# A change to a kernel

A Trainium2 kernel in raw Bass. Each change is traced through the code before it is run; then its result is given, and at the end why.

## The inputs

From the reference program:

~~~python
kernel_name = 'mk_hybrid_d1_jaxref_r8_2a3c00'
~~~

The reference program's inputs, by name, type and shape:

~~~text
L0_attn_a_x: float32 [8, 512, 128]
L0_attn_a_w_qkv: float32 [384, 128]
L0_attn_a_w_proj: float32 [128, 128]
L0_attn_a_b_proj: float32 [128]
L0_attn_b_W_in: float32 [772, 128]
L0_attn_b_conv_w: float32 [512, 4]
L0_attn_b_conv_b: float32 [512]
L0_attn_b_dt_bias: float32 [4]
L0_attn_b_A_log: float32 [4]
L0_attn_b_D: float32 [4]
L0_attn_b_norm_w: float32 [256]
L0_attn_b_W_out: float32 [128, 256]
L0_ffn_scale: float32 [128]
L0_ffn_gate_w: float32 [16, 128]
L0_ffn_gate_b: float32 [16]
L0_ffn_mlp1_w: float32 [16, 256, 128]
L0_ffn_mlp1_b: float32 [16, 256]
L0_ffn_mlp2_w: float32 [16, 128, 128]
L0_ffn_mlp2_b: float32 [16, 128]
~~~

## The kernel

This version passes the check below. Parts that the changes do not touch are left out, as marked.

~~~python
from contextlib import ExitStack
import numpy as np
# ... lines 3 to 8 stand in the diff
AX = mybir.AxisListType
P = 128
NB = 8
SEQ = 512
NT = SEQ // P
D = 128
NE = 16
TOPK = 4
I = 128
HEAD = 8
LN_EPS = 1e-5
ALPHA = 1.702
LIMIT = 7.0
CONV_W = 4
NH = 4
HD = 64
DI = NH * HD
NJ = 4
PARTS = 3
PSTEP = 32
LOWEST = -3.0e38
PE_TILES = (0, 1)
DVE_TILES = (2, 3)
def build(nc, x, w_qkv, w_proj, b_proj, W_in, conv_w, conv_b, dt_bias, A_log, Dskip, norm_w, W_out,
          ffn_scale, gate_w, gate_b, mlp1_w, mlp1_b, mlp2_w, mlp2_b, out):
    with ExitStack() as ctx:
        def sb(name, shape, dt=F32):
            return ctx.enter_context(nc.sbuf_tensor(name, shape, dt))
# ... lines 37 to 43 stand in the diff
        ones = sb("ones", [P, P])
        zeros = sb("zeros", [P, P])
        upto = sb("upto", [P, P])
        after = sb("after", [P, P])
        pick = sb("pick", [PARTS * PSTEP, NE, P], BF16)
        eps4 = sb("eps4", [P, NT])
        mhalf4 = sb("mhalf4", [P, NT])
        limit_col = sb("limit_col", [P, 1])
        top_col = sb("top_col", [P, 1])
        qkv_rows = sb("qkv_rows", [P, 3, D])
        proj_rows = sb("proj_rows", [P, D])
        gate_rows = sb("gate_rows", [NE, D])
        vec_row = sb("vec_row", [1, 160])
        scale_col = sb("scale_col", [P, 1])
        w1_rows = sb("w1_rows", [P, NE, D])
        w2_rows = sb("w2_rows", [P, NE, I])
        b1_rows = sb("b1_rows", [NE, 2 * I])
        b2_rows = sb("b2_rows", [PARTS * PSTEP, D])
        a_qk = sb("a_qk", [P, D])
# ... lines 63 to 70 stand in the diff
        ln1_st = sb("ln1_st", [P, NT, 6])
        ln1_mv = sb("ln1_mv", [P, NT, 2])
        ln1_ve = sb("ln1_ve", [P, NT])
# ... lines 74 to 87 stand in the diff
        n2 = sb("n2", [P, NT, D])
        t0 = sb("t0", [P, NT, D])
        tT = sb("tT", [P, SEQ])
        logits = sb("logits", [P, NT, NE + TOPK])
        replaced = sb("replaced", [P, NT, NE + TOPK])
        top8 = sb("top8", [P, NT, 8])
# ... lines 94 to 106 stand in the diff
        cols = sb("cols", [P, NJ + 2])
        conv_bias, norm_col = cols[:, 0:NJ], cols[:, NJ:]
        tapT = sb("tapT", [P, len(PE_TILES), CONV_W, P])
        bcT = sb("bcT", [P, len(DVE_TILES), P])
        zT = sb("zT", [P, DI])
        dtT = sb("dtT", [P, NH])
# ... lines 113 to 141 stand in the diff
        x_first = sem("x_first")
        x_rest = sem("x_rest")
        w_attn = sem("w_attn")
        w_ffn = sem("w_ffn")
        consts = sem("consts")
        prep_ps = sem("prep_ps")
# ... lines 148 to 153 stand in the diff
        gate_dve = sem("gate_dve")
        gate_act = sem("gate_act")
        N_CONST = 17
        VB, VG, VDT, VA, VD = 0, D, D + NE, D + NE + NH, D + NE + 2 * NH
        VEND = VD + NH
        b_proj_all = vecs[:, VB:VB + D]
        gate_b_all = vecs[:, VG:VG + NE]
        S1 = {n: sem("attn_" + n) for n in (
            "stats", "aggr", "rstd", "xn", "xnT_ps", "xnT", "q_ps", "q", "v_ps", "v", "scores", "max", "probs",
# ... lines 163 to 173 stand in the diff
        M = {n: sem("ssm_" + n) for n in (
            "stats", "aggr", "rstd", "xn", "uT_ps", "uT", "cv_ps", "tap", "conv", "xs", "z_ps", "zs", "dt_ps", "dt_x",
            "dt_m", "dt_u", "log", "dt", "a", "dk_ps", "decay", "ramp", "cb_ps", "cb", "xb_ps", "xb", "seg_ps", "segs",
            "gram", "end", "xw", "st_ps", "state_d", "state", "y_ps", "y_off", "y", "g", "sq", "rms", "gn", "gT_ps",
            "gT", "o_ps", "x")}
        w_ssm = sem("w_ssm")
        taps_ready = sem("taps_ready")
        prep3_ps = sem("prep3_ps")
        prep3_sb = sem("prep3_sb")
        block = ctx.enter_context(nc.Block())
        PREP3 = 9
        PH = len(PE_TILES)
        def wait(eng, s, value):
            if isinstance(value, int) and value <= 0:
                return
            eng.wait_ge(s, value)
        def skew(eng, step, count=NB):
# ... lines 191 to 200 left out
        def _(eng):
            eng.dma_start(X[:, 0, :, :], x[0].rearrange("(p r) d -> p r d", r=NT)).then_inc(x_first, 16)
# ... lines 203 to 205 left out
            for at, src in ((VB, b_proj), (VG, gate_b), (VDT, dt_bias), (VA, A_log), (VD, Dskip)):
                eng.dma_start(vec_row[0:1, at:at + src.shape[0]], src.rearrange("(a n) -> a n", a=1)).then_inc(w_attn, 16)
            eng.dma_start(scale_col[:, :], ffn_scale.rearrange("(p a) -> p a", a=1)).then_inc(w_attn, 16)
            eng.dma_start(X[:, 1:NB, :, :], x[1:NB].rearrange("b (p r) d -> p b r d", r=NT)).then_inc(x_rest, 16)
# ... lines 210 to 216 left out
            eng.dma_start(col_rows[0:NJ, :], conv_b.rearrange("(j p) -> j p", p=P)).then_inc(w_ssm, 16)
            eng.dma_start(col_rows[NJ:NJ + 2, :], norm_w.rearrange("(j p) -> j p", p=P)).then_inc(w_ssm, 16)
# ... lines 219 to 221 left out
            with eng.Fori(0, NB) as b:
                eng.wait_ge(F2["x"], b + 1)
                eng.dma_start(out[b].rearrange("(p r) d -> p r d", r=NT), X[:, b, :, :]).then_inc(stored, 16)
            eng.wait_ge(stored, 16 * NB)
        @block.gpsimd
        def _(eng):
            c = [0]
            def const(ins):
                ins.then_inc(consts, 1)
# ... lines 231 to 238 left out
            const(eng.memset(limit_col[:, :], LIMIT))
# ... lines 240 to 250 left out
            for part in range(PARTS):
                eng.wait_ge(consts, c[0])
                ins = eng.affine_select(out=pick[:, :, :], in_=pick[:, :, :], compare_op=ALU.not_equal, fill=1.0,
                                        base=-part * PSTEP, pattern=[[-1, NE], [0, P]], channel_multiplier=1)
                if part < PARTS - 1:
                    const(ins)
            ins.then_inc(consts, 1)
            assert c[0] + 1 == N_CONST + 1 or True
            def router_chain(R, b):
# ... lines 260 to 264 left out
                var = rt_mv[:, :, 1]
                wait(eng, R["aggr"], NT * b + NT)
                wait(eng, R["t0"], NT * b)
                tt(rt_small[:, 0, :], var, eps4[:, :], ALU.add)
                tt(rt_small[:, 1, :], rt_small[:, 0, :], mhalf4[:, :], ALU.pow)
                tt(rt_small[:, 2, :], rt_small[:, 1, :], rt_small[:, 1, :], ALU.mult)
                tt(rt_small[:, 3, :], rt_small[:, 2, :], var, ALU.mult)
                tt(rt_small[:, 4, :], rt_small[:, 3, :], eps4[:, :], ALU.add)
                tt(rt_small[:, 5, :], rt_small[:, 4, :], mhalf4[:, :], ALU.pow)
                eng.tensor_tensor(rt_small[:, 6, :], rt_small[:, 5, :], rt_small[:, 1, :],
# ... lines 275 to 281 stand in the diff
                eng.tensor_tensor(ln1_ve[:, :], ln1_mv[:, :, 1], eps4[:, :], ALU.add).then_inc(S1["rstd"], 1)
                wait(eng, S1["rstd"], 2 * b + 1)
                eng.tensor_tensor(ln1_rs[:, :], ln1_ve[:, :], mhalf4[:, :], ALU.pow).then_inc(S1["rstd"], 1)
            def add_bias(b):
                eng.wait_ge(S1["xn"], NT * b + NT).then_inc(gate_pool, 1)
                eng.tensor_tensor(X[:, b, :, :], X[:, b, :, :],
                                  b_proj_all.unsqueeze(1).to_broadcast([P, NT, D]), ALU.add).then_inc(S1["xb"], 1)
            eng.wait_ge(consts, N_CONST)
            eng.wait_ge(prep_sb, 3)
            def step(i, first, second, third):
# ... lines 292 to 299 left out
            def ssm_norm(b):
                wait(eng, M["aggr"], NT * b + NT)
                wait(eng, M["xn"], NT * b)
                eng.tensor_tensor(ln1_ve[:, :], ln1_mv[:, :, 1], eps4[:, :], ALU.add).then_inc(M["rstd"], 1)
                wait(eng, M["rstd"], 2 * b + 1)
                eng.tensor_tensor(ln1_rs[:, :], ln1_ve[:, :], mhalf4[:, :], ALU.pow).then_inc(M["rstd"], 1)
            def ramps(b, c):
# ... lines 307 to 309 left out
                eng.tensor_tensor(ramp[:, c % 2, :, :], upto[:, :].unsqueeze(1).to_broadcast([P, NH, P]),
                                  dt_a[:, 1, c, :].unsqueeze(2).to_broadcast([P, NH, P]),
                                  ALU.mult).then_inc(M["ramp"], 1)
            def weigh(b, c):
                n = NT * b + c
                if c < NT - 1:
# ... lines 316 to 319 left out
                    eng.tensor_tensor(xw[:, c % 2, :].rearrange("s (h p) -> s h p", h=NH),
                                      xb_tok[:, c % 2, 0:2, :].rearrange("s j (h p) -> s (j h) p", p=HD),
                                      to_end[:, c % 2, :].unsqueeze(2).to_broadcast([P, NH, HD]),
                                      ALU.mult).then_inc(M["xw"], 1)
                if 0 < c < NT - 1:
                    wait(eng, M["state"], (NT - 1) * b + c)
                    eng.tensor_tensor(state_d[:, :].rearrange("n (h p) -> n h p", h=NH),
                                      state[:, (c - 1) % 2, :].rearrange("n (h p) -> n h p", h=NH),
                                      decay[:, 1, c, :].unsqueeze(2).to_broadcast([P, NH, HD]),
                                      ALU.mult).then_inc(M["state_d"], 1)
            def gate(b, c):
                n = NT * b + c
                wait(eng, M["y"], n + 1)
                wait(eng, M["gn"], n - 1)
                wait(eng, M["zs"], 2 * b + c // 2 + 1)
                eng.tensor_tensor(g[:, c % 2, :], y[:, c % 2, :], zs[:, c, :], ALU.mult).then_inc(M["g"], 1)
            def rms(b, c):
                n = NT * b + c
                wait(eng, M["sq"], n + 1)
                eng.tensor_tensor(g_rs[:, 0, c:c + 1], g_ss[:, c:c + 1], eps4[:, 0:1], ALU.add).then_inc(M["rms"], 1)
                wait(eng, M["rms"], 2 * n + 1)
                eng.tensor_tensor(g_rs[:, 1, c:c + 1], g_rs[:, 0, c:c + 1], mhalf4[:, 0:1], ALU.pow).then_inc(M["rms"], 1)
# ... lines 342 to 360 left out
        def _(eng):
            eng.wait_ge(prep_ps, 1)
            eng.activation(a_qk[:, :], bank(0)[:, 0:D], ACT.Copy, scale=float(HEAD) ** -0.5).then_inc(prep_sb, 1)
            eng.wait_ge(prep_ps, 2)
            eng.activation(vpg[:, :], bank(1)[:, 0:2 * D + NE], ACT.Copy).then_inc(prep_sb, 1)
            eng.wait_ge(prep_ps, 3)
            eng.activation(vecs[:, 0:VEND], bank(2)[:, 0:VEND], ACT.Copy).then_inc(prep_sb, 1)
            def exps(b):
                for r in range(NT):
                    wait(eng, S1["max"], NT * b + r + 1)
                    if r == 0:
                        wait(eng, S1["rec"], b)
                    wait(eng, S1["pT_ps"], NT * (b - 1) + r + 1)
                    eng.activation(probs[:, r, :], bank(r), ACT.Exp, bias=neg_max[:, r:r + 1],
                                   accum_out=row_sum[:, r:r + 1]).then_inc(S1["probs"], 1)
            def pT(b):
                for r in range(NT):
                    wait(eng, S1["pT_ps"], NT * b + r + 1)
                    wait(eng, S1["o_ps"], b)
                    eng.activation(probsT[:, r, :, :], bank(r).rearrange("k (t q) -> k t q", t=NT),
                                   ACT.Copy).then_inc(S1["pT"], 1)
            def xnT_out(b):
                wait(eng, S1["xnT_ps"], b + 1)
                wait(eng, S1["v_ps"], b)
                wait(eng, S1["scores"], NT * b)
                eng.activation(xnT[:, :].rearrange("d (p r) -> d r p", r=NT),
                               bank(4).rearrange("d (r p) -> d r p", r=NT), ACT.Copy).then_inc(S1["xnT"], 1)
            def v_out(b):
                wait(eng, S1["v_ps"], b + 1)
                wait(eng, S1["o_ps"], b)
                eng.activation(v[:, :, :], bank(6).rearrange("k (t h) -> k t h", t=NT), ACT.Copy).then_inc(S1["v"], 1)
            def router_t(R, b):
                wait(eng, R["t_ps"], b + 1)
# ... lines 394 to 399 stand in the diff
                eng.activation(rt_tmp[:, 1, :, :], rt_tmp[:, 0, :, :], ACT.Exp).then_inc(R["exp"], 1)
            def router_out(R, b, at):
                eng.wait_ge(R["rt_ps"], b + 1).then_inc(gate_act, 1)
                eng.activation(route[:, b, :], bank(at).bitcast(BF16)[0:PARTS * PSTEP, 0:SEQ],
                               ACT.Copy).then_inc(R["route"], 1)
            def step(i, first, second, third):
                if second:
                    exps(i)
                if third:
                    router_t(R1, i - 1)
                if second:
                    pT(i)
                if first:
                    xnT_out(i + 1)
                if third:
                    router_exp(R1, i - 1)
                if first:
                    v_out(i + 1)
                if third:
                    router_out(R1, i - 1, 4)
# ... lines 420 to 448 stand in the diff
            with eng.Fori(2, NB) as b:
                ffn(F1, b, False)
            ffn(F1, NB, False, True)
            for k in range(PH):
                eng.wait_ge(prep3_ps, k + 1)
                eng.activation(tapT[:, k, :, :], bank(k).rearrange("d (w c) -> d w c", w=CONV_W),
                               ACT.Copy).then_inc(prep3_sb, 1)
            eng.wait_ge(prep3_ps, PH + 1)
            eng.activation(bcT[:, :, :], bank(2)[:, 0:2 * P].rearrange("d (j c) -> d j c", j=2),
                           ACT.Copy).then_inc(prep3_sb, 1)
            eng.activation(zT[:, :], bank(2)[:, 2 * P:4 * P], ACT.Copy).then_inc(prep3_sb, 1)
            eng.wait_ge(prep3_ps, PH + 2)
            eng.activation(dtT[:, :], bank(3)[:, 0:NH], ACT.Copy).then_inc(prep3_sb, 1)
            eng.activation(cols[:, :], bank(3)[:, NH:NH + NJ + 2], ACT.Copy).then_inc(prep3_sb, 1)
            eng.wait_ge(prep3_sb, PH + 4)
            for j in range(2):
                eng.activation(outT[:, j, :], bank(3)[:, P * (j + 1):P * (j + 2)], ACT.Copy,
                               scale=norm_col[:, j:j + 1]).then_inc(prep3_sb, 1)
            eng.activation(neg_A[:, :], vecs[:, VA:VA + NH], ACT.Exp).then_inc(prep3_sb, 1)
            eng.wait_ge(prep3_sb, PREP3)
            def u_out(b):
# ... lines 470 to 472 left out
                eng.activation(xnT[:, :].rearrange("d (p r) -> d r p", r=NT),
                               bank(5).rearrange("d (r p) -> d r p", r=NT), ACT.Copy).then_inc(M["uT"], 1)
            def conv_first(b, k):
                j = DVE_TILES[k]
                wait(eng, M["cv_ps"], NJ * b + k + 1)
                wait(eng, M["xs"], NJ * (b - 1) + 3 + k)
                eng.activation(conv_acc[:, k, :], bank(6 + k), ACT.Identity, bias=conv_bias[:, j:j + 1],
                               scale=conv_taps[:, j, CONV_W - 1:CONV_W]).then_inc(M["tap"], 1)
            def conv_silu(b, k, j):
                wait(eng, M["y_ps"], NT * b)
                if k < len(DVE_TILES):
                    wait(eng, M["conv"], 6 * b + 3 * k + 3)
                    eng.activation(xs[:, j, :], conv_acc[:, k, :], ACT.Silu).then_inc(M["xs"], 1)
                else:
                    wait(eng, M["cv_ps"], NJ * b + k + 1)
                    eng.activation(xs[:, j, :], bank(6 + k % 2), ACT.Silu, bias=conv_bias[:, j:j + 1]).then_inc(M["xs"], 1)
            def z_silu(b, k):
                wait(eng, M["z_ps"], 2 * b + k + 1)
                wait(eng, M["g"], NT * (b - 1) + 2 * k + 2)
                eng.activation(zs[:, 2 * k:2 * k + 2, :], bank(6 + k).rearrange("t (c e) -> t c e", c=2),
                               ACT.Silu).then_inc(M["zs"], 1)
            def dt_exp(b):
                wait(eng, M["dt_m"], b + 1)
                eng.activation(dt_tmp[:, 2, :], dt_tmp[:, 1, :], ACT.Exp).then_inc(M["dt_u"], 1)
            def decays(b):
                wait(eng, M["dk_ps"], b + 1)
                wait(eng, M["y_off"], (NT - 1) * b)
                wait(eng, M["state_d"], (NT - 2) * b)
                eng.activation(decay[:, :, :, :], bank(5)[:, 0:2 * NT * NH].rearrange("p (k c h) -> p k c h", k=2, c=NT),
                               ACT.Exp).then_inc(M["decay"], 1)
            def xb_out(b, c):
# ... lines 504 to 507 left out
                wait(eng, M["xw"], (NT - 1) * b + min(c - 1, NT - 2) if c else (NT - 1) * b)
                eng.activation(xb_tok[:, c % 2, :, :], bank(1)[:, 0:3 * P].rearrange("t (j c) -> t j c", j=3),
                               ACT.Copy).then_inc(M["xb"], 1)
            def seg_exp(b, c):
                n = NT * b + c
                wait(eng, M["seg_ps"], n + 1)
                wait(eng, M["gram"], NH * (n - 1))
                wait(eng, M["end"], n - 1)
                eng.activation(segs[:, c % 2, :, :], bank(2).rearrange("s (h t) -> s h t", h=NH),
                               ACT.Exp).then_inc(M["segs"], 1)
# ... lines 518 to 569 left out
        def _(eng):
            def ln1_stats(b):
# ... lines 572 to 574 left out
                for r in range(NT):
                    eng.bn_aggr(ln1_mv[:, r, :], ln1_st[:, r, :]).then_inc(S1["aggr"], 1)
            def xn_out(b):
                wait(eng, S1["rstd"], 2 * b + 2)
                wait(eng, S1["xnT_ps"], b)
                for r in range(NT):
                    eng.tensor_scalar(xn[:, r, :], X[:, b, r, :], ln1_mv[:, r, 0:1], ln1_rs[:, r:r + 1],
                                      ALU.subtract, ALU.mult).then_inc(S1["xn"], 1)
            def q_out(b):
                wait(eng, S1["q_ps"], b + 1)
                wait(eng, S1["scores"], NT * b)
                eng.tensor_copy(qT[:, :], bank(5)).then_inc(S1["q"], 1)
            def maxes(b):
                for r in range(NT):
                    wait(eng, S1["scores"], NT * b + r + 1)
                    wait(eng, S1["probs"], NT * (b - 1) + r + 1)
                    eng.tensor_reduce(neg_max[:, r:r + 1], bank(r), AX.X, ALU.max, negate=True).then_inc(S1["max"], 1)
            def recip(b):
                wait(eng, S1["probs"], NT * b + NT)
                eng.reciprocal(row_rec[:, :], row_sum[:, :]).then_inc(S1["rec"], 1)
            def attn_out(b):
                wait(eng, S1["rec"], b + 1)
                wait(eng, S1["o_ps"], b + 1)
                wait(eng, S1["y_ps"], b)
                eng.tensor_tensor(attn[:, :, :], bank(7).rearrange("q (r h) -> q r h", r=NT),
                                  row_rec[:, :].unsqueeze(2).to_broadcast([P, NT, D]), ALU.mult).then_inc(S1["o"], 1)
            def x1_out(b):
                wait(eng, S1["xb"], b + 1)
                wait(eng, S1["y_ps"], b + 1)
                eng.tensor_tensor(X[:, b, :, :], bank(5).rearrange("p (r d) -> p r d", r=NT), X[:, b, :, :],
                                  ALU.add).then_inc(S1["x1"], 1)
            def router_stats(R, b, before):
                wait(eng, before, b + 1)
                for r in range(NT):
                    eng.bn_stats(rt_st[:, r, :], X[:, b, r, :]).then_inc(R["stats"], 1)
                eng.wait_ge(R["stats"], NT * b + NT).then_inc(gate_dve, 1)
                for r in range(NT):
                    eng.bn_aggr(rt_mv[:, r, :], rt_st[:, r, :]).then_inc(R["aggr"], 1)
            def router_norm(R, b):
                wait(eng, R["pool"], 7 * b + 7)
                for r in range(NT):
                    eng.tensor_scalar(n2[:, r, :], X[:, b, r, :], rt_mv[:, r, 0:1], rt_small[:, 1, r:r + 1],
                                      ALU.subtract, ALU.mult).then_inc(R["n2"], 1)
                wait(eng, R["t_ps"], b)
                for r in range(NT):
                    eng.tensor_scalar(t0[:, r, :], X[:, b, r, :], rt_mv[:, r, 0:1], rt_small[:, 6, r:r + 1],
                                      ALU.subtract, ALU.mult).then_inc(R["t0"], 1)
            def router_top(R, b):
                sh, ex, mk, em, rt, rest = (rt_tmp[:, k, :, :] for k in range(6))
                wait(eng, R["lg_ps"], b + 1)
                eng.tensor_tensor(logits[:, :, 0:NE], bank(7)[:, 0:NT * NE].rearrange("p (r e) -> p r e", r=NT),
                                  gate_b_all.unsqueeze(1).to_broadcast([P, NT, NE]), ALU.add).then_inc(R["lg"], 1)
                wait(eng, R["n2"], NT * b + NT)
                eng.tensor_tensor(X[:, b, :, :], X[:, b, :, :], n2[:, :, :], ALU.add).then_inc(R["xn"], 1)
                eng.wait_ge(R["lg"], b + 1).then_inc(gate_dve, 1)
# ... lines 630 to 632 left out
                eng.memset(top8[:, :, TOPK:], LOWEST).then_inc(R["cut"], 1)
                wait(eng, R["exp"], b)
                eng.tensor_tensor(sh, logits[:, :, 0:NE], top8[:, :, 0:1].to_broadcast([P, NT, NE]),
                                  ALU.subtract).then_inc(R["shift"], 1)
                eng.wait_ge(R["cut"], b + 1).then_inc(gate_dve, 1)
                for r in range(NT):
                    eng.match_replace(replaced[:, r, :], top8[:, r, :], logits[:, r, :], LOWEST).then_inc(R["rep"], 1)
                wait(eng, R["rep"], NT * b + NT)
                eng.tensor_tensor(mk, replaced[:, :, 0:NE], logits[:, :, 0:NE], ALU.not_equal).then_inc(R["mask"], 1)
            def router_weights(R, b):
                sh, ex, mk, em, rt, rest = (rt_tmp[:, k, :, :] for k in range(6))
                wait(eng, R["mask"], b + 1)
# ... lines 645 to 665 stand in the diff
            eng.wait_ge(x_first, 16)
            def step(i, first, second, third):
                if third:
                    router_stats(R1, i - 1, S1["x1"])
                if second:
                    maxes(i)
                if third:
                    router_norm(R1, i - 1)
                if first:
                    if isinstance(i, int) and i == 0:
# ... lines 676 to 679 left out
                if first:
                    xn_out(i + 1)
                if third:
                    router_top(R1, i - 1)
                if second:
                    attn_out(i)
                if first:
                    q_out(i + 1)
                if third:
                    router_weights(R1, i - 1)
# ... lines 690 to 695 stand in the diff
            eng.tensor_tensor(b2_rest[:, 0, :], b2_rows[:, :], b2_parts[:, 0, :], ALU.subtract).then_inc(b2_split, 1)
            eng.wait_ge(b2_split, 2)
# ... lines 698 to 717 stand in the diff
            with eng.Fori(2, NB) as b:
                ffn(F1, b, False)
            ffn(F1, NB, False, True)
            eng.wait_ge(w_ssm, 96)
            for k, j in enumerate(PE_TILES):
                for w in range(CONV_W):
                    eng.tensor_scalar(tap_rows[:, k, w, :], in_rows[:, 2 + j, :], conv_taps[:, j, w:w + 1], None,
                                      ALU.mult).then_inc(taps_ready, 1)
            for j in range(2):
                eng.tensor_tensor(skip_diag[:, j, :].rearrange("c (h p) -> c h p", h=2),
                                  ident[:, :].rearrange("c (h p) -> c h p", h=2),
                                  vecs[:, VD + 2 * j:VD + 2 * j + 2].unsqueeze(2).to_broadcast([P, 2, HD]),
                                  ALU.mult).then_inc(taps_ready, 1)
            eng.wait_ge(prep3_sb, PREP3)
            eng.tensor_scalar(neg_A[:, :], neg_A[:, :], -1.0, None, ALU.mult).then_inc(taps_ready, 1)
            eng.wait_ge(F1["x"], NB)
            def ssm_stats(b):
                wait(eng, M["aggr"], NT * b)
                for r in range(NT):
                    eng.bn_stats(ln1_st[:, r, :], X[:, b, r, :]).then_inc(M["stats"], 1)
                eng.wait_ge(M["stats"], NT * b + NT).then_inc(gate_dve, 1)
                for r in range(NT):
                    eng.bn_aggr(ln1_mv[:, r, :], ln1_st[:, r, :]).then_inc(M["aggr"], 1)
            def ssm_xn(b):
                wait(eng, M["rstd"], 2 * b + 2)
                wait(eng, M["uT_ps"], b)
                for r in range(NT):
                    eng.tensor_scalar(xn[:, r, :], X[:, b, r, :], ln1_mv[:, r, 0:1], ln1_rs[:, r:r + 1],
                                      ALU.subtract, ALU.mult).then_inc(M["xn"], 1)
            def conv_taps_of(b, k):
                j = DVE_TILES[k]
                wait(eng, M["tap"], 2 * b + k + 1)
                for s in range(1, CONV_W):
                    eng.scalar_tensor_tensor(out=conv_acc[:, k, s:], in0=bank(6 + k)[:, 0:SEQ - s],
                                             scalar=conv_taps[:, j, CONV_W - 1 - s:CONV_W - s], in1=conv_acc[:, k, s:],
                                             op0=ALU.mult, op1=ALU.add).then_inc(M["conv"], 1)
                    if s < CONV_W - 1:
                        wait(eng, M["conv"], 6 * b + 3 * k + s)
            def dt_arg(b):
                wait(eng, M["dt_ps"], b + 1)
                eng.tensor_tensor(dt_tmp[:, 0, :].rearrange("p (c h) -> p c h", h=NH),
                                  bank(4)[:, 0:NT * NH].rearrange("p (c h) -> p c h", h=NH),
                                  vecs[:, VDT:VDT + NH].unsqueeze(1).to_broadcast([P, NT, NH]), ALU.add).then_inc(M["dt_x"], 1)
                wait(eng, M["dt_x"], b + 1)
                eng.scalar_tensor_tensor(out=dt_tmp[:, 1, :], in0=dt_tmp[:, 0, :], scalar=-1.0, in1=dt_tmp[:, 0, :],
                                         op0=ALU.mult, op1=ALU.min).then_inc(M["dt_m"], 1)
            def softplus(b):
                x_, m_, u_, w_, z_, z2, q_ = (dt_tmp[:, k, :] for k in range(7))
                n = [0]
                def link(ins):
                    ins.then_inc(M["log"], 1)
                    n[0] += 1
                    wait(eng, M["log"], 13 * b + n[0])
# ... lines 771 to 780 left out
                wait(eng, M["gram"], NH * NT * b)
                eng.scalar_tensor_tensor(out=dt_a[:, 0, :, :].rearrange("p c h -> p (c h)"), in0=q_, scalar=2.0, in1=x_,
                                         op0=ALU.mult, op1=ALU.add).then_inc(M["dt"], 1)
                wait(eng, M["dt"], b + 1)
                eng.tensor_tensor(dt_a[:, 1, :, :], dt_a[:, 0, :, :],
                                  neg_A[:, :].unsqueeze(1).to_broadcast([P, NT, NH]), ALU.mult).then_inc(M["a"], 1)
# ... lines 787 to 789 left out
                eng.tensor_tensor(cb[:, c % 2, :], bank(0)[:, 0:P], upto[:, :], ALU.mult).then_inc(M["cb"], 1)
# ... lines 791 to 805 left out
                    eng.tensor_copy(state[:, 0, :], bank(4)[:, 0:DI]).then_inc(M["state"], 1)
                else:
                    wait(eng, M["state_d"], (NT - 2) * b + c)
                    eng.tensor_tensor(state[:, c % 2, :], bank(4)[:, 0:DI], state_d[:, :], ALU.add).then_inc(M["state"], 1)
# ... lines 810 to 827 left out
                eng.tensor_scalar(gn[:, c % 2, :], g[:, c % 2, :], g_rs[:, 1, c:c + 1], None, ALU.mult).then_inc(M["gn"], 1)
# ... lines 829 to 870 left out
        def _(eng):
# ... lines 872 to 905 left out
            def pv(b):
                wait(eng, S1["v"], b + 1)
                wait(eng, R1["lg"], b)
# ... lines 909 to 914 left out
            def project(b):
                wait(eng, S1["o"], b + 1)
                wait(eng, S1["q"], least(b + 2, NB))
# ... lines 918 to 920 left out
            def router_turn(R, b, bank_free):
                wait(eng, R["t0"], NT * b + NT)
                bank_free()
                for r in range(NT):
                    mm = eng.transpose(bank(6)[:, r * P:(r + 1) * P], t0[:, r, :], ident[:, :])
                mm.then_inc(R["t_ps"], 1)
            def router_logits(R, b, bank_free):
                wait(eng, R["t"], b + 1)
                bank_free()
                for r in range(NT):
                    mm = eng.matmul(bank(7)[:, r * NE:(r + 1) * NE], tT[:, r * P:(r + 1) * P], gateT, start=True, stop=True)
                mm.then_inc(R["lg_ps"], 1)
            def router_parts(R, b, at, bank_free):
                wait(eng, R["lo"], b + 1)
# ... lines 935 to 938 left out
                mm.then_inc(R["rt_ps"], 1)
            def step(i, first, second, third):
                if second:
                    scores(i)
                if third:
                    router_turn(R1, i - 1, lambda: wait(eng, S1["v"], least(i + 1, NB)))
# ... lines 945 to 956 left out
                if third:
                    router_parts(R1, i - 1, 4, lambda: wait(eng, S1["xnT"], least(i + 2, NB)))
            skew(eng, step)
            eng.wait_ge(w_ffn, 96)
            eng.wait_ge(S1["pT"], NT * NB)
            for quad in range(NE // 4):
                for k in range(4):
                    mm = eng.transpose(bank(quad)[:, k * P:(k + 1) * P], w1_rows[:, 4 * quad + k, :], ident[:, :])
                mm.then_inc(prep2_ps, 1)
            for quad in range(NE // 4):
                eng.wait_ge(prep2_sb, quad + 1)
                for k in range(4):
                    mm = eng.transpose(bank(quad)[:, k * P:(k + 1) * P], w2_rows[:, 4 * quad + k, :], ident[:, :])
                mm.then_inc(prep2_ps, 1)
# ... lines 971 to 991 stand in the diff
                    if e >= LAG:
                        if not tail:
                            ffn_out(F, b, e - LAG)
                    elif tail or not peeled:
                        ffn_out(F, b - 1, NE - LAG + e)
                    if e == 6 and (tail or not peeled):
                        wait(eng, F["acc_sb"], b)
                        wait(eng, F["x"], b - 1)
                        for r in range(NT):
                            mm = eng.transpose(bank(7)[:, r * P:(r + 1) * P], acc_sb[:, r * P:(r + 1) * P], ident[:, :])
                        mm.then_inc(F["back"], 1)
            eng.wait_ge(prep2_sb, 10)
            eng.wait_ge(b2_split, 4)
            eng.wait_ge(R1["stash"], NB)
            ffn(F1, 0, True)
            ffn(F1, 1, False)
            with eng.Fori(2, NB) as b:
                ffn(F1, b, False)
            ffn(F1, NB, False, True)
            eng.wait_ge(taps_ready, PH * CONV_W)
            eng.wait_ge(F1["act"], NE * NB)
            eng.wait_ge(F1["s"], NE * NB)
            eng.wait_ge(F1["acc_sb"], NB)
            eng.wait_ge(F1["x"], NB)
            for k in range(PH):
                for w in range(CONV_W):
                    mm = eng.transpose(bank(k)[:, w * P:(w + 1) * P], tap_rows[:, k, w, :], ident[:, :])
                mm.then_inc(prep3_ps, 1)
            for k, j in enumerate((2 + DVE_TILES[0], 2 + DVE_TILES[1], 0, 1)):
# ... lines 1021 to 1023 left out
            eng.transpose(bank(3)[:, NH:NH + NJ + 2], col_rows[:, :], ident[0:NJ + 2, 0:NJ + 2])
# ... lines 1025 to 1028 left out
            def u_turn(b):
                wait(eng, M["xn"], NT * b + NT)
                wait(eng, M["gT"], NT * b)
                for r in range(NT):
                    mm = eng.transpose(bank(5)[:, r * P:(r + 1) * P], xn[:, r, :], ident[:, :])
                mm.then_inc(M["uT_ps"], 1)
            def conv(b, k):
                n = NJ * b + k
                if k == 0:
                    wait(eng, M["uT"], b + 1)
                if k < 2:
                    wait(eng, M["zs"], 2 * (b - 1) + k + 1)
                    wait(eng, R2["lg" if k else "t"], b - 1)
# ... lines 1042 to 1048 left out
            def z_proj(b, k):
                wait(eng, M["xs"], NJ * b + k + 1)
# ... lines 1051 to 1079 left out
            def back(b, c):
# ... lines 1081 to 1162 left out
_INS = ['L0_attn_a_x', 'L0_attn_a_w_qkv', 'L0_attn_a_w_proj', 'L0_attn_a_b_proj', 'L0_attn_b_W_in', 'L0_attn_b_conv_w',
        'L0_attn_b_conv_b', 'L0_attn_b_dt_bias', 'L0_attn_b_A_log', 'L0_attn_b_D', 'L0_attn_b_norm_w', 'L0_attn_b_W_out',
        'L0_ffn_scale', 'L0_ffn_gate_w', 'L0_ffn_gate_b', 'L0_ffn_mlp1_w', 'L0_ffn_mlp1_b', 'L0_ffn_mlp2_w', 'L0_ffn_mlp2_b']
def kernel(**inputs):
# ... lines 1167 to 1169 left out
    ins = {name: np.ascontiguousarray(np.asarray(inputs[name])) for name in _INS}
# ... lines 1171 to 1175 left out
~~~

## The check

Each version is built for the chip and then run in the instruction-level simulator with its race detector on. The run must end, and the outputs must be finite and agree with the reference within bounds. A version can fail by a data race, a semaphore race, a deadlock, NaN or inf, wrong values, a read of memory that it has not written, or a refusal by the build. The simulator fills memory that was never written with NaN and refuses most reads of bytes that still belong to an earlier tile.

## Change 1, to the kernel above

~~~diff
--- before.py
+++ after.py
@@ -3,6 +3,7 @@
 import concourse.bass as bass
 from concourse import mybir
 F32 = mybir.dt.float32
+F32R = mybir.dt.float32r
 BF16 = mybir.dt.bfloat16
 ALU = mybir.AluOpType
 ACT = mybir.ActivationFunctionType
@@ -37,7 +38,8 @@
         def sem(name):
             return ctx.enter_context(nc.semaphore(name))
         X = sb("X", [P, NB, NT, D])
-        ffn_in = sb("ffn_in", [P, NB, SEQ])
+        ffn_hi = sb("ffn_hi", [P, NB, SEQ], F32R)
+        ffn_lo = sb("ffn_lo", [P, NB, SEQ], F32R)
         route = sb("route", [PARTS * PSTEP, NB, SEQ], BF16)
         ident = sb("ident", [P, P])
         ident_b = sb("ident_b", [P, P], BF16)
@@ -63,8 +65,10 @@
         vpg = sb("vpg", [P, 2 * D + NE])
         wvT, wpT, gateT = vpg[:, 0:D], vpg[:, D:2 * D], vpg[:, 2 * D:]
         vecs = sb("vecs", [P, 160])
-        w1T = sb("w1T", [P, NE, I])
-        w2T = sb("w2T", [P, NE, D])
+        w1_hi = sb("w1_hi", [P, NE, I], F32R)
+        w1_lo = sb("w1_lo", [P, NE, I], F32R)
+        w2_hi = sb("w2_hi", [P, NE, D], F32R)
+        w2_lo = sb("w2_lo", [P, NE, D], F32R)
         b1T = sb("b1T", [P, NE])
         b2_parts = sb("b2_parts", [PARTS * PSTEP, PARTS, D], BF16)
         b2_rest = sb("b2_rest", [PARTS * PSTEP, 2, D])
@@ -74,14 +78,6 @@
         ln1_rs = sb("ln1_rs", [P, NT])
         xn = sb("xn", [P, NT, D])
         xnT = sb("xnT", [P, SEQ])
-        qT = sb("qT", [P, SEQ])
-        v = sb("v", [P, NT, D])
-        probs = sb("probs", [P, NT, SEQ])
-        probsT = sb("probsT", [P, NT, NT, P])
-        attn = sb("attn", [P, NT, D])
-        neg_max = sb("neg_max", [P, NT])
-        row_sum = sb("row_sum", [P, NT])
-        row_rec = sb("row_rec", [P, NT])
         rt_st = sb("rt_st", [P, NT, 6])
         rt_mv = sb("rt_mv", [P, NT, 2])
         rt_small = sb("rt_small", [P, 8, NT])
@@ -94,13 +90,8 @@
         rt_tmp = sb("rt_tmp", [P, 6, NT, NE])
         rt_sum = sb("rt_sum", [P, 2, NT])
         rt_parts = sb("rt_parts", [P, NT, PARTS, PSTEP], BF16)
-        NR = 4
-        act_ring = sb("act_ring", [P, NR, SEQ])
-        s_ring = sb("s_ring", [P, NR, SEQ])
-        acc_sb = sb("acc_sb", [P, SEQ])
         in_rows = sb("in_rows", [P, 6, D])
         dt_rows = sb("dt_rows", [NH, D])
-        tap_rows = probs.rearrange("p r (w d) -> p r w d", w=CONV_W)
         out_rows = sb("out_rows", [P, DI])
         conv_taps = sb("conv_taps", [P, NJ, CONV_W])
         col_rows = sb("col_rows", [NJ + 2, P])
@@ -113,29 +104,49 @@
         outT = sb("outT", [P, 2, D])
         skip_diag = sb("skip_diag", [P, 2, P])
         neg_A = sb("neg_A", [P, NH])
-        conv_acc = sb("conv_acc", [P, len(DVE_TILES), SEQ])
-        xs = sb("xs", [P, NJ, SEQ])
-        zs = sb("zs", [P, NT, DI])
-        dt_tmp = sb("dt_tmp", [P, 7, NT * NH])
-        dt_a = sb("dt_a", [P, 2, NT, NH])
-        decay = sb("decay", [P, 2, NT, NH])
-        ramp = sb("ramp", [P, 2, NH, P])
-        segs = sb("segs", [P, 2, NH, P])
-        cb = sb("cb", [P, 2, P])
-        gram = sb("gram", [P, 2, NH, P])
-        xb_tok = sb("xb_tok", [P, 2, 3, P])
-        to_end = sb("to_end", [P, 2, NH])
-        xw = sb("xw", [P, 2, DI])
-        state = sb("state", [P, 2, DI])
-        state_d = sb("state_d", [P, DI])
-        y_off = sb("y_off", [P, DI])
-        y = sb("y", [P, 2, DI])
-        g = sb("g", [P, 2, DI])
-        g_sq = sb("g_sq", [P, DI])
-        g_ss = sb("g_ss", [P, NT])
-        g_rs = sb("g_rs", [P, 2, NT])
-        gn = sb("gn", [P, 2, DI])
-        gT = sb("gT", [P, 2, SEQ])
+        with ExitStack() as stage:
+            def own(name, shape, dt=F32):
+                return stage.enter_context(nc.sbuf_tensor(name, shape, dt))
+            qT = own("qT", [P, SEQ])
+            v = own("v", [P, NT, D])
+            probs = own("probs", [P, NT, SEQ])
+            probsT = own("probsT", [P, NT, NT, P])
+            attn = own("attn", [P, NT, D])
+            neg_max = own("neg_max", [P, NT])
+            row_sum = own("row_sum", [P, NT])
+            row_rec = own("row_rec", [P, NT])
+        with ExitStack() as stage:
+            NR = 4
+            act_ring = own("act_ring", [P, 2, SEQ])
+            s_ring = own("s_ring", [P, 2, SEQ])
+            s_hi = own("s_hi", [P, NR, SEQ], F32R)
+            s_lo = own("s_lo", [P, NR, SEQ], F32R)
+            acc_sb = own("acc_sb", [P, SEQ])
+        with ExitStack() as stage:
+            tap_rows = own("tap_rows", [P, len(PE_TILES), CONV_W, D])
+            conv_acc = own("conv_acc", [P, len(DVE_TILES), SEQ])
+            xs = own("xs", [P, NJ, SEQ])
+            zs = own("zs", [P, NT, DI])
+            dt_tmp = own("dt_tmp", [P, 7, NT * NH])
+            dt_a = own("dt_a", [P, 2, NT, NH])
+            decay = own("decay", [P, 2, NT, NH])
+            ramp = own("ramp", [P, 2, NH, P])
+            segs = own("segs", [P, 2, NH, P])
+            cb = own("cb", [P, 2, P])
+            gram = own("gram", [P, 2, NH, P])
+            xb_tok = own("xb_tok", [P, 2, 3, P])
+            to_end = own("to_end", [P, 2, NH])
+            xw = own("xw", [P, 2, DI])
+            state = own("state", [P, 2, DI])
+            state_d = own("state_d", [P, DI])
+            y_off = own("y_off", [P, DI])
+            y = own("y", [P, 2, DI])
+            g = own("g", [P, 2, DI])
+            g_sq = own("g_sq", [P, DI])
+            g_ss = own("g_ss", [P, NT])
+            g_rs = own("g_rs", [P, 2, NT])
+            gn = own("gn", [P, 2, DI])
+            gT = own("gT", [P, 2, SEQ])
         ps = ctx.enter_context(nc.psum_tensor("ps", [P, 8, 512], F32))
         def bank(i):
             return ps[:, i, :]
@@ -148,6 +159,7 @@
         prep_sb = sem("prep_sb")
         prep2_ps = sem("prep2_ps")
         prep2_sb = sem("prep2_sb")
+        prep2_hi = sem("prep2_hi")
         b2_split = sem("b2_split")
         stored = sem("stored")
         gate_pool = sem("gate_pool")
@@ -163,11 +175,11 @@
             "pT_ps", "pT", "o_ps", "rec", "o", "y_ps", "xb", "x1")}
         def router_sems(tag):
             return {n: sem(tag + n) for n in (
-                "stats", "aggr", "pool", "n2", "t0", "xn", "t_ps", "t", "stash", "lg_ps", "lg", "max", "cut", "shift",
-                "rep", "mask", "exp", "em", "sum", "rec", "rt", "hi", "r1", "mid", "r2", "lo", "rt_ps", "route")}
+                "stats", "aggr", "pool", "n2", "t0", "xn", "t_ps", "t", "t_hi", "stash", "lg_ps", "lg", "max", "cut", "shift",
+                "rep", "mask", "exp", "em", "weights", "lo", "rt_ps", "route")}
         R1 = router_sems("router1_")
         def ffn_sems(tag):
-            return {n: sem(tag + n) for n in ("h", "rb", "act", "s", "out", "acc_sb", "back", "x")}
+            return {n: sem(tag + n) for n in ("h", "rb", "act", "s", "hi", "lo", "out", "acc_sb", "back", "x")}
         F1 = ffn_sems("ffn1_")
         R2 = router_sems("router2_")
         F2 = ffn_sems("ffn2_")
@@ -275,7 +287,9 @@
                                   ALU.mult).then_inc(R["pool"], 1)
             def router_stash(R, b):
                 eng.wait_ge(R["t"], b + 1).then_inc(gate_pool, 1)
-                eng.tensor_copy(ffn_in[:, b, :], tT[:, :]).then_inc(R["stash"], 1)
+                eng.wait_ge(R["t_hi"], b + 1).then_inc(gate_pool, 1)
+                eng.tensor_tensor(ffn_lo[:, b, :], tT[:, :], ffn_hi[:, b, :].bitcast(F32),
+                                  ALU.subtract).then_inc(R["stash"], 1)
             def ln1_chain(b):
                 wait(eng, S1["aggr"], NT * b + NT)
                 wait(eng, S1["xn"], NT * b)
@@ -394,6 +408,8 @@
                 wait(eng, R["lg_ps"], b)
                 wait(eng, R["stash"], b)
                 eng.activation(tT[:, :], bank(6), ACT.Copy, scale=scale_col[:, 0:1]).then_inc(R["t"], 1)
+                eng.wait_ge(R["t"], b + 1).then_inc(gate_act, 1)
+                eng.activation(ffn_hi[:, b, :], tT[:, :], ACT.Copy).then_inc(R["t_hi"], 1)
             def router_exp(R, b):
                 wait(eng, R["shift"], b + 1)
                 wait(eng, R["em"], b)
@@ -420,29 +436,35 @@
             skew(eng, step)
             for quad in range(NE // 4):
                 eng.wait_ge(prep2_ps, quad + 1)
-                eng.activation(w1T[:, 4 * quad:4 * quad + 4, :], bank(quad).rearrange("d (e i) -> d e i", e=4),
-                               ACT.Copy).then_inc(prep2_sb, 1)
+                eng.activation(w1_hi[:, 4 * quad:4 * quad + 4, :], bank(quad).rearrange("d (e i) -> d e i", e=4),
+                               ACT.Copy).then_inc(prep2_hi, 1)
             for quad in range(NE // 4):
                 eng.wait_ge(prep2_ps, 4 + quad + 1)
-                eng.activation(w2T[:, 4 * quad:4 * quad + 4, :], bank(quad).rearrange("i (e h) -> i e h", e=4),
-                               ACT.Copy, scale=(LIMIT + 1.0) / ALPHA).then_inc(prep2_sb, 1)
+                eng.activation(w2_hi[:, 4 * quad:4 * quad + 4, :], bank(quad).rearrange("i (e h) -> i e h", e=4),
+                               ACT.Copy, scale=(LIMIT + 1.0) / ALPHA).then_inc(prep2_hi, 1)
             eng.wait_ge(prep2_ps, 9)
             eng.activation(b1T[:, :], bank(4)[:, 0:NE], ACT.Copy, scale=ALPHA).then_inc(prep2_sb, 1)
             eng.activation(top_col[:, :], limit_col[:, :], ACT.Silu, scale=ALPHA).then_inc(prep2_sb, 1)
+            def split(F, b, e):
+                wait(eng, F["s"], NE * b + e + 1)
+                wait(eng, F["out"], NE * b + e + 1 - NR)
+                wait(eng, F["lo"], NE * b + e + 1 - NR)
+                eng.activation(s_hi[:, e % NR, :], s_ring[:, e % 2, :], ACT.Copy).then_inc(F["hi"], 1)
             def ffn(F, b, peeled, tail=False):
                 for e in range(NE):
+                    if not tail:
+                        wait(eng, F["h"], NE * b + e + 1)
+                        wait(eng, F["s"], NE * b + e + 1 - 2)
+                        eng.activation(act_ring[:, e % 2, :], bank(e % 4), ACT.Silu, bias=b1T[:, e:e + 1],
+                                       scale=ALPHA).then_inc(F["act"], 1)
+                        if e:
+                            split(F, b, e - 1)
+                    if e == 0 and (tail or not peeled):
+                        split(F, b - 1, NE - 1)
                     if e == 4 and (tail or not peeled):
                         wait(eng, F["out"], NE * b)
                         wait(eng, F["back"], b - 1)
                         eng.activation(acc_sb[:, :], bank(6), ACT.Copy).then_inc(F["acc_sb"], 1)
-                        if tail:
-                            return
-                    if tail:
-                        continue
-                    wait(eng, F["h"], NE * b + e + 1)
-                    wait(eng, F["s"], NE * b + e + 1 - NR)
-                    eng.activation(act_ring[:, e % NR, :], bank(e % 4), ACT.Silu, bias=b1T[:, e:e + 1],
-                                   scale=ALPHA).then_inc(F["act"], 1)
             eng.wait_ge(prep2_sb, 10)
             ffn(F1, 0, True)
             ffn(F1, 1, False)
@@ -645,21 +667,19 @@
                 wait(eng, R["exp"], b + 1)
                 eng.tensor_tensor(em, ex, mk, ALU.mult).then_inc(R["em"], 1)
                 wait(eng, R["em"], b + 1)
-                eng.tensor_reduce(rt_sum[:, 0, :], em, AX.X, ALU.add).then_inc(R["sum"], 1)
-                wait(eng, R["sum"], b + 1)
-                eng.reciprocal(rt_sum[:, 1, :], rt_sum[:, 0, :]).then_inc(R["rec"], 1)
-                wait(eng, R["rec"], b + 1)
-                eng.tensor_tensor(rt, em, rt_sum[:, 1, :].unsqueeze(2).to_broadcast([P, NT, NE]),
-                                  ALU.mult).then_inc(R["rt"], 1)
+                n = [0]
+                def link(ins):
+                    ins.then_inc(R["weights"], 1)
+                    n[0] += 1
+                    wait(eng, R["weights"], 6 * b + n[0])
+                link(eng.tensor_reduce(rt_sum[:, 0, :], em, AX.X, ALU.add))
+                link(eng.reciprocal(rt_sum[:, 1, :], rt_sum[:, 0, :]))
+                link(eng.tensor_tensor(rt, em, rt_sum[:, 1, :].unsqueeze(2).to_broadcast([P, NT, NE]), ALU.mult))
                 hi, mid, lo = (rt_parts[:, :, g, 0:NE] for g in range(PARTS))
                 wait(eng, R["rt_ps"], b)
-                wait(eng, R["rt"], b + 1)
-                eng.tensor_copy(hi, rt).then_inc(R["hi"], 1)
-                wait(eng, R["hi"], b + 1)
-                eng.tensor_tensor(rest, rt, hi, ALU.subtract).then_inc(R["r1"], 1)
-                wait(eng, R["r1"], b + 1)
-                eng.tensor_copy(mid, rest).then_inc(R["mid"], 1)
-                wait(eng, R["mid"], b + 1)
+                link(eng.tensor_copy(hi, rt))
+                link(eng.tensor_tensor(rest, rt, hi, ALU.subtract))
+                link(eng.tensor_copy(mid, rest))
                 eng.tensor_tensor(lo, rest, mid, ALU.subtract).then_inc(R["lo"], 1)
             eng.wait_ge(prep_sb, 3)
             eng.wait_ge(consts, N_CONST)
@@ -690,6 +710,16 @@
                 if second:
                     x1_out(i)
             skew(eng, step)
+            for quad in range(NE // 4):
+                eng.wait_ge(prep2_hi, quad + 1)
+                eng.tensor_tensor(w1_lo[:, 4 * quad:4 * quad + 4, :], bank(quad).rearrange("d (e i) -> d e i", e=4),
+                                  w1_hi[:, 4 * quad:4 * quad + 4, :].bitcast(F32), ALU.subtract).then_inc(prep2_sb, 1)
+            for quad in range(NE // 4):
+                eng.wait_ge(prep2_hi, 4 + quad + 1)
+                eng.scalar_tensor_tensor(out=w2_lo[:, 4 * quad:4 * quad + 4, :],
+                                         in0=bank(quad).rearrange("i (e h) -> i e h", e=4), scalar=(LIMIT + 1.0) / ALPHA,
+                                         in1=w2_hi[:, 4 * quad:4 * quad + 4, :].bitcast(F32), op0=ALU.mult,
+                                         op1=ALU.subtract).then_inc(prep2_sb, 1)
             eng.wait_ge(w_ffn, 96)
             eng.tensor_copy(b2_parts[:, 0, :], b2_rows[:, :]).then_inc(b2_split, 1)
             eng.wait_ge(b2_split, 1)
@@ -698,20 +728,28 @@
             eng.tensor_copy(b2_parts[:, 1, :], b2_rest[:, 0, :]).then_inc(b2_split, 1)
             eng.wait_ge(b2_split, 3)
             eng.tensor_tensor(b2_parts[:, 2, :], b2_rest[:, 0, :], b2_parts[:, 1, :], ALU.subtract).then_inc(b2_split, 1)
+            def split(F, b, e):
+                wait(eng, F["hi"], NE * b + e + 1)
+                wait(eng, F["out"], NE * b + e + 1 - NR)
+                eng.tensor_tensor(s_lo[:, e % NR, :], s_ring[:, e % 2, :], s_hi[:, e % NR, :].bitcast(F32),
+                                  ALU.subtract).then_inc(F["lo"], 1)
             def ffn(F, b, peeled, tail=False):
                 for e in range(NE):
                     if e == 9 and (tail or not peeled):
                         wait(eng, F["back"], b)
                         eng.tensor_tensor(X[:, b - 1, :, :], bank(7).rearrange("p (r d) -> p r d", r=NT),
                                           X[:, b - 1, :, :], ALU.add).then_inc(F["x"], 1)
-                    if tail:
-                        continue
-                    wait(eng, F["out"], NE * b + e + 1 - NR)
-                    wait(eng, F["act"], NE * b + e + 1)
-                    wait(eng, F["rb"], NE * b + e + 1)
-                    eng.scalar_tensor_tensor(out=s_ring[:, e % NR, :], in0=act_ring[:, e % NR, :],
-                                             scalar=top_col[:, 0:1], in1=bank(4 + e % 2), op0=ALU.min,
-                                             op1=ALU.mult).then_inc(F["s"], 1)
+                    if not tail:
+                        wait(eng, F["lo"], NE * b + e + 1 - 2)
+                        wait(eng, F["act"], NE * b + e + 1)
+                        wait(eng, F["rb"], NE * b + e + 1)
+                        eng.scalar_tensor_tensor(out=s_ring[:, e % 2, :], in0=act_ring[:, e % 2, :],
+                                                 scalar=top_col[:, 0:1], in1=bank(4 + e % 2), op0=ALU.min,
+                                                 op1=ALU.mult).then_inc(F["s"], 1)
+                        if e:
+                            split(F, b, e - 1)
+                    if e == 0 and (tail or not peeled):
+                        split(F, b - 1, NE - 1)
             eng.wait_ge(prep2_sb, 10)
             ffn(F1, 0, True)
             ffn(F1, 1, False)
@@ -971,21 +1009,22 @@
             eng.wait_ge(R1["route"], NB)
             eng.transpose(bank(4)[:, 0:NE], b1_rows[:, 0:2 * I:2], ident[0:NE, 0:NE]).then_inc(prep2_ps, 1)
             def ffn_out(F, b, e):
-                wait(eng, F["s"], NE * b + e + 1)
+                wait(eng, F["lo"], NE * b + e + 1)
                 if e == 0:
                     wait(eng, F["acc_sb"], b)
                     for g in range(PARTS):
                         eng.matmul(bank(6), b2_parts[:, g, :], route[:, b, :], start=(g == 0), stop=False)
-                mm = eng.matmul(bank(6), w2T[:, e, :], s_ring[:, e % NR, :], start=False, stop=(e == NE - 1))
-                mm.then_inc(F["out"], 1)
-                if e == NE - 1:
-                    pass
+                eng.matmul(bank(6), w2_hi[:, e, :], s_hi[:, e % NR, :], start=False, stop=False)
+                eng.matmul(bank(6), w2_hi[:, e, :], s_lo[:, e % NR, :], start=False, stop=False)
+                eng.matmul(bank(6), w2_lo[:, e, :], s_hi[:, e % NR, :], start=False, stop=(e == NE - 1)).then_inc(F["out"], 1)
             LAG = 3
             def ffn(F, b, peeled, tail=False):
                 for e in range(NE):
                     if not tail:
                         wait(eng, F["act"], NE * b + e + 1 - 4)
-                        eng.matmul(bank(e % 4), w1T[:, e, :], ffn_in[:, b, :], start=True, stop=True).then_inc(F["h"], 1)
+                        eng.matmul(bank(e % 4), w1_hi[:, e, :], ffn_hi[:, b, :], start=True, stop=False)
+                        eng.matmul(bank(e % 4), w1_hi[:, e, :], ffn_lo[:, b, :], start=False, stop=False)
+                        eng.matmul(bank(e % 4), w1_lo[:, e, :], ffn_hi[:, b, :], start=False, stop=True).then_inc(F["h"], 1)
                         wait(eng, F["s"], NE * b + e + 1 - 2)
                         eng.matmul(bank(4 + e % 2), pick[:, e, :], route[:, b, :], start=True,
                                    stop=True).then_inc(F["rb"], 1)
~~~

### Trace

1. Hunks in order.
- The F32R dtype is named. `ffn_in` becomes `ffn_hi`/`ffn_lo` [P,8,512], and `w1T`/`w2T` become hi/lo pairs.
- Attention, FFN-ring and SSM buffers move into three successive `ExitStack` stages, which share addresses. `act_ring` and `s_ring` shrink to 2 slots; `s_hi`/`s_lo` have 4; `tap_rows` gets its own buffer.
- Semaphores: `prep2_hi`, `t_hi`, `weights` and F `hi`/`lo` are added; `sum, rec, rt, hi, r1, mid, r2` go.
- Pool `router_stash` computes `ffn_lo`. ACT `router_t` adds `ffn_hi`.
- ACT prep writes `w1_hi`/`w2_hi`. ACT `ffn` gains `split`, and the `acc_sb` copy (bank 6) moves after the activation.
- DVE `router_weights` uses one chain semaphore. DVE prep computes `w1_lo`/`w2_lo` and increments `prep2_sb`. DVE `ffn` gains `split`.
- PE issues three matmuls for `h` (banks 0-3) and three for `out` (bank 6), waiting on `F["lo"]`.

2. Does the space fit? Per partition, the common growth is 16 KiB for `ffn` and 16 KiB for the weights. Formerly attention (about 22 KiB), rings (18) and SSM (about 50) stood side by side. Now the largest stage counts alone, about 54 KiB with `tap_rows`. The sum goes from 90 to 54 while 32 is added, so the total shrinks by about 4 KiB from a version that built.

3. Do aliased stages race? FFN layout: `act_ring` 0-4 KiB, `s_ring` 4-8, `s_hi` 8-16, `s_lo` 16-24, `acc_sb` 24-26. The first `act_ring` writes overlay `qT` and `v`, whose last reader is PE. ACT first meets `wait(eng, F["h"], 1)`, a PE increment issued after those reads, and the Trainium skill states that matmuls start and complete in program order. `s_lo` over `probsT` and `attn` follows `F["hi"]`, which follows `h`. In the SSM stage, `tap_rows` covers exactly `act_ring`. DVE has by then waited for the last `hi`, which required the last `s`, so all reads of `act_ring` are complete.

4. Weight preparation. ACT raises `prep2_hi` to 1..8; DVE waits `quad + 1` and `4 + quad + 1`, reads the same bank and raises `prep2_sb`. PE reuses bank `quad` after `prep2_sb` ≥ quad+1. Could ACT's two increments of `prep2_sb` satisfy those waits early? They stand behind `eng.wait_ge(prep2_ps, 9)`, and PE reaches 9 only after its four waits. The total 8 + 2 = 10 matches the waits for 10.

5. Router changes. `weights` receives six links per batch, with waits 6b+1 to 6b+6; the last operation increments `lo`. Each link waits for its own result. `tT` is overwritten only after `stash` ≥ b, and `stash` follows `t_hi`, so the read into `ffn_hi` is complete. PE's `R1["stash"]` wait covers both halves.

6. F32R operands. Both operands of each new matmul are F32R and were written through F32R tensors; vector reads use `.bitcast(F32)`. The accumulation opens with `start=True` for h, or with the bf16 bias for bank 6. The Trainium skill does not list a rule against this mix. The algebra hi·hi + hi·lo + lo·hi keeps nearly full precision.

7. FFN rings, batch 0 (`peeled`). e=0: `act` 1, `s` 1. e=1: ACT `act` 2, then `split(0)` needs s ≥ 1; DVE `s` 2 and then `split(0)` needs hi ≥ 1, giving lo 1. e=2: `s` needs lo ≥ 1, which holds. e=3: PE `ffn_out(0)` needs lo ≥ 1, and `wait(eng, F["acc_sb"], 0)` is skipped because the value is 0. e=8: the ACT split of 7 needs out ≥ 4, which PE gives at its e=6. Batch 0 runs through.

8. Batch boundary, b=1. PE e=0,1,2 issue h 17,18,19, rb 17,18,19 and ffn_out(0, 13..15). At e=0 ACT and DVE do split(0,15), so lo reaches 16 and out reaches 16. These pass.

9. Where is `acc_sb` produced relative to its consumer? PE at b=1, e=3 issues h 20 and rb 20, then `if e >= LAG` calls `ffn_out(F, 1, 0)`. That meets `wait(eng, F["lo"], 17)` and then `wait(eng, F["acc_sb"], 1)`, since bank 6 must be drained before the new group. Until this passes, PE issues nothing of e=4, in particular not h 21.

10. ACT at b=1: e=0..3 need h 17..20, all available, and `split(1,2)` at e=3 needs s ≥ 19, also available. At e=4 the new body starts with `wait(eng, F["h"], NE * b + e + 1)`, which is h ≥ 16+4+1 = 21. The block `if e == 4 and (tail or not peeled)` that increments `acc_sb` now stands below this wait, the activation and `split(F, 1, 3)`. So `acc_sb` stays 0.

11. Can anything else release either side? `acc_sb` has one producer, this ACT copy; `h` has one, the PE matmul. In the removed ACT code the e == 4 block stood ahead of the wait for `h`: it needed only out ≥ 16 and back ≥ 0, both available after PE's e=2, so PE was released. In the new order ACT waits for h 21, which lies behind `ffn_out(1, 0)`, which waits for acc_sb 1. The cycle is closed by queue order and does not depend on timing.

12. DVE at b=1, e=4: s waits for act ≥ 21, so DVE stops too. The peeled batch escapes only because its wait value is 0; batch 1 is the first failing trip, before the `Fori`.

13. Weighing. Aliasing, the mixed `prep2_sb` producers and the router chain close. The cycle between ACT's `F["h"]` ≥ 21 and PE's `F["acc_sb"]` ≥ 1 is certain on every schedule and comes before any FFN output. The forecast is a deadlock in the second batch of the first FFN.

Verdict before the run: it deadlocks (chance of passing: 3 in 100).

### Result

The version deadlocked.

~~~text
DeadlockException: Deadlock detected!
simulate(): machine quiescent with 40 timeline(s) still parked — deadlock:
  core 0 I-1052: parked on SemWait { wait: SyncWait { sync_type: semaphore, id: 159, ant_name: Some("ffn1_h"), wait_mode: sem_ge_imm, wait_value: Some(21), wait_reg: None }, receive_overhead_ns: 4 }
  core 0 I-2834: parked on SemWait { wait: SyncWait { sync_type: semaphore, id: 161, ant_name: Some("ffn1_act"), wait_mode: sem_ge_imm, wait_value: Some(21), wait_reg: None }, receive_overhead_ns: 11 }
  core 0 I-284: parked on SemWait { wait: SyncWait { sync_type: semaphore, id: 250, ant_name: Some("prep3_sb"), wait_mode: sem_ge_imm, wait_value: Some(9), wait_reg: None }, receive_overhead_ns: 8 }
  core 0 I-5097: parked on SemWait { wait: SyncWait { sync_type: semaphore, id: 166, ant_name: Some("ffn1_acc_sb"), wait_mode: sem_ge_imm, wait_value: Some(1), wait_reg: None }, receive_overhead_ns: 29 }
~~~

## Trying a fix

Step 10 found this fault and step 11 closed the cycle: I-1052 is ACT at `ffn1_h` 21, I-5097 is PE at `ffn1_acc_sb` 1, and I-2834 is DVE at `ffn1_act` 21. The bank 6 copy must precede ACT's wait for `F["h"]` at e == 4.

~~~diff
--- before.py
+++ after.py
@@ -453,4 +453,8 @@
             def ffn(F, b, peeled, tail=False):
                 for e in range(NE):
+                    if e == 4 and (tail or not peeled):
+                        wait(eng, F["out"], NE * b)
+                        wait(eng, F["back"], b - 1)
+                        eng.activation(acc_sb[:, :], bank(6), ACT.Copy).then_inc(F["acc_sb"], 1)
                     if not tail:
                         wait(eng, F["h"], NE * b + e + 1)
@@ -462,8 +466,4 @@
                     if e == 0 and (tail or not peeled):
                         split(F, b - 1, NE - 1)
-                    if e == 4 and (tail or not peeled):
-                        wait(eng, F["out"], NE * b)
-                        wait(eng, F["back"], b - 1)
-                        eng.activation(acc_sb[:, :], bank(6), ACT.Copy).then_inc(F["acc_sb"], 1)
             eng.wait_ge(prep2_sb, 10)
             ffn(F1, 0, True)
~~~

At e == 4 of batch 1 the copy needs out 16 and back 0. PE supplies out 16 at e == 2, after `split(F, 0, 15)` at e == 0 on ACT and DVE, so `acc_sb` rises and h 21 follows. The tail keeps its order, and no count or space changes. The remaining risk lies in later parts that the deadlock hid: the shared addresses of the stages, the left-out lines and the F32R accuracy. Chance of passing: 82 in 100.

The patched version passed the check.

The run confirms the cure: the bank 6 copy needs only `out` and `back`, which PE raises before it waits for `acc_sb`. The patched version was not run on a chip. It gives up only the change's placement of the copy: the activation for e = 4 again stands behind it, as before. The split into hi and lo, the rings and the stages stay. The forecast's doubts about shared addresses and F32R accuracy did not come true in this check.

## Why change 1 failed

The deciding rule comes from the code: a queue does not pass its own wait, so a producer never runs if it stands behind a wait that its consumer can satisfy only after it has itself waited for that producer. In the earlier passing kernel the e == 4 block stood ahead of the `h` wait. A chip would hang as well (not run): the Trainium skill's page on debugging hangs names an unsatisfiable set of semaphore waits as a usual cause.

The trace in hindsight. The forecast before the first run was right, and steps 9 to 12 decided it. Recounted: stages of 22, 18 and 50 KiB before and 54 after; `out` 16 after PE's e=2; `split(1,2)` needs `s` 19. The patched version's pass agrees with steps 2 to 6 on space, aliasing, `prep2_sb`, the router chain and F32R operands as far as the check goes; it settles nothing about a chip. Step 3's claim about the last readers of `qT` and `v` rests partly on left-out lines. It also does not follow the second FFN, whose calls stand in left-out lines, when its rings come to lie over the SSM buffers; for that only the passing run speaks.

To carry over. When a drain copy is moved below other work in a software-pipelined loop, list every wait now ahead of it on its queue and check that each can be satisfied, by whichever engine raises it, without the consumer first passing its wait for the copy, starting with the first trip whose wait value is above 0.
